# A change to a kernel

A Trainium2 kernel in raw Bass. Each change is traced through the code before it is run; then its result is given, and at the end why.

## The inputs

From the reference program:

~~~python
kernel_name = 'mk_decoder_postln_d1_seqx_r4_be45d5'
~~~

The reference program's inputs, by name, type and shape:

~~~text
x: float32 [16, 256, 256]
ctx_1024: float32 [16, 256, 256]
mask_BxS2_bk0: bool [16, 256]
L0_attn_W_in: float32 [2064, 256]
L0_attn_b_in: float32 [2064]
L0_attn_in_ln_w: float32 [256]
L0_attn_in_ln_b: float32 [256]
L0_attn_W_out: float32 [256, 512]
L0_attn_out_ln_w: float32 [256]
L0_attn_out_ln_b: float32 [256]
L0_attn_smear_factor: float32 [16]
L0_attn_log_scale: float32 [16]
L0_xattn_g1: float32 [256]
L0_xattn_b1: float32 [256]
L0_xattn_g2: float32 [256]
L0_xattn_b2: float32 [256]
L0_xattn_Wq: float32 [256, 1024]
L0_xattn_Wkv: float32 [256, 2048]
L0_xattn_Wout: float32 [1024, 256]
L0_ffn_Wr: float32 [256, 8]
L0_ffn_br: float32 [8]
L0_ffn_W1: float32 [8, 256, 1024]
L0_ffn_b1: float32 [8, 1024]
L0_ffn_W2: float32 [8, 1024, 256]
L0_ffn_b2: float32 [8, 256]
~~~

## The kernel

This version passes the check below. Parts that the changes do not touch are left out, as marked.

~~~python
from contextlib import ExitStack
import numpy as np
import concourse.bass as bass
from concourse import mybir
F32 = mybir.dt.float32
F32R = mybir.dt.float32r
U8 = mybir.dt.uint8
I32 = mybir.dt.int32
U32 = mybir.dt.uint32
ALU = mybir.AluOpType
ACT = mybir.ActivationFunctionType
AX_X = mybir.AxisListType.X
P = 128
B, S, D = 16, 256, 256
TC = S // P
KC = D // P
EPS = 1e-5
HEADS = 16
DH_A = 32
D_EXP = HEADS * DH_A
EC = D_EXP // P
HPC = P // DH_A
W_COLS = 4 * D_EXP + HEADS
# ... lines 24 to 27 left out
N_KEYS = 2 * S
NC = N_KEYS // P
# ... lines 30 to 34 left out
SLOTS = 256
# ... lines 36 to 38 left out
JUNK = SPARE + (N_TILES + 1) * SLOTS
# ... lines 40 to 46 left out
    def __init__(self, sem, per, start=None):
        self.sem, self.per = sem, per
        self.start = per if start is None else start
    def at(self, b, n):
        return b * self.per + (self.start + n)
def decoder_layer(nc, x, ctx_in, mask, w_in_t, w_out_t, wq, wkv, wout, cols, rows, heads_rows, y_bias, wr,
# ... lines 53 to 57 left out
    with stack:
        def sem(name):
            return stack.enter_context(nc.semaphore(name))
        def sig(name, per, start=None):
# ... lines 62 to 68 left out
        with ExitStack() as inner:
            def half(name, shape):
# ... lines 71 to 81 left out
        expert_phase(nc, sem, w1, b1, w2, b2, x2_dram, list_dram, out, ident, gates, slots, counts)
def self_phase(nc, sem, sig, x, w_in_t, w_out_t, wq, wkv, wout, wr, cols, rows, heads_rows, y_bias, x1_dram, list_dram,
               ident, wq_s, wkv_s, wox, wr_s, col, row):
    FILLS = 12
    WO, XT, YP, QP, KP, PP, VP = 0, 2, 3, 4, 6, 8, 10
    LN_OUT, LN_RES, LN_X = 1, 2, 3
    LNS = 3
    PROB_RING, PT_RING = 6, 4
    with ExitStack() as stack:
        def sb(name, shape, dt=F32):
# ... lines 92 to 94 left out
        win = sb("win", [P, KC, W_COLS])
# ... lines 96 to 111 left out
        x_raw = sb("x_raw", [P, TC, D])
        zx = sb("zx", [P, TC, D])
        xn_t = sb("xn_t", [P, KC, S])
# ... lines 115 to 141 left out
        res1 = sb("res1", [P, TC, D])
# ... lines 143 to 147 left out
        proj = [bank(f"proj{i}") for i in range(2)]
# ... lines 149 to 155 left out
        x_loaded, again_loaded = sig("x_loaded", 16), sig("again_loaded", 16, 0)
        parts_loaded = [sig(f"parts_loaded{g}", 16 * 8) for g in range(HPC)]
        x1_stored = sig("x1_stored", 16)
        ln_steps, stats_ready = sig("ln_steps", 4), sig("stats_ready", LNS)
        var_ready, rstd_ready = sig("var_ready", LNS), sig("rstd_ready", LNS)
        zx_ready, x_res_ready, x1_ready = sig("zx_ready", 1), sig("x_res_ready", 1), sig("x1_ready", 1)
        proj_filled = sig("proj_filled", FILLS)
        proj_taken = [sig(f"proj_taken{i}", FILLS // 2) for i in range(2)]
# ... lines 164 to 171 left out
        av_done, gated = sig("av_done", HEADS), sig("gated", 2, 0)
# ... lines 173 to 175 left out
        def _(sp):
            def rows_of(nb):
                return x[nb].rearrange("(c p) d -> p c d", p=P)
            def pass_wait(s, value):
                sp.wait_ge(s.sem, value)
                sp.sem_inc(passed["sp"], 1)
            def spread_parts(b):
                sp.wait_ge(k_split.sem, k_split.at(b, 2))
                for g in range(HPC):
# ... lines 185 to 187 left out
                    sp.wait_ge(score_filled.sem, score_filled.at(b, EC * g + EC))
# ... lines 189 to 191 left out
                    for n in range(2):
                        sp.dma_start(k_parts[3 * DH_A + n * HEADS:3 * DH_A + (n + 1) * HEADS, g, :, :].bitcast(F32),
                                     pos_parts[32 * n:32 * n + HEADS, :].bitcast(F32).unsqueeze(1).broadcast_to([HEADS, EC, S])).then_inc(parts_loaded[g].sem, 16)
            sp.dma_start(x_raw[:], rows_of(0)).then_inc(x_loaded.sem, 16)
            sp.dma_start(col[:], cols).then_inc(in_weights, 16)
            sp.dma_start(row[:], rows.broadcast_to([P, rows.shape[1]])).then_inc(in_weights, 16)
            sp.dma_start(win[:], w_in_t.rearrange("(k p) n -> p k n", p=P)).then_inc(in_weights, 16)
            sp.dma_start(x_again[:], rows_of(0)).then_inc(again_loaded.sem, 16)
            sp.wait_ge(consts, N_CONSTS)
            sp.dma_start(list_dram[0:JUNK, :].rearrange("(p n) a -> p (n a)", p=P), zero_list[:]).then_inc(list_zeroed, 16)
            sp.wait_ge(zx_ready.sem, zx_ready.at(-1, 1))
            sp.dma_start(x_raw[:], rows_of(1)).then_inc(x_loaded.sem, 16)
            sp.wait_ge(consts_v, N_VCONSTS)
            spread_parts(-1)
            sp.dma_start(wkv_s[:], wkv.rearrange("(k p) n -> p k n", p=P)).then_inc(late_weights, 16)
            sp.dma_start(wq_s[:], wq.rearrange("(k p) n -> p k n", p=P)).then_inc(late_weights, 16)
            sp.dma_start(wox[:], wout.rearrange("(m p) n -> p m n", p=P)).then_inc(late_weights, 16)
            sp.dma_start(wr_s[:], wr.rearrange("(k p) n -> p k n", p=P)).then_inc(late_weights, 16)
            with sp.Fori(0, B) as b:
                pass_wait(x_res_ready, x_res_ready.at(b, 1))
                sp.dma_start(x_again[:], rows_of(b)).then_inc(again_loaded.sem, 16)
                pass_wait(x1_ready, x1_ready.at(b, 1))
                sp.dma_start(x1_dram.rearrange("(b c p) d -> b p c d", c=TC, p=P)[b], x1[:]).then_inc(x1_stored.sem, 16)
                pass_wait(zx_ready, zx_ready.at(b, 1))
                sp.dma_start(x_raw[:], rows_of((b + 2) % B)).then_inc(x_loaded.sem, 16)
                spread_parts(b)
            sp.wait_ge(x1_ready.sem, x1_ready.at(B, 1))
            sp.dma_start(x1_dram.rearrange("(b c p) d -> b p c d", c=TC, p=P)[B], x1[:]).then_inc(x1_stored.sem, 16)
            sp.wait_ge(x1_stored.sem, x1_stored.at(B, 16))
            sp.wait_ge(list_zeroed, 16)
            sp.wait_ge(late_weights, N_LATE)
            sp.wait_ge(x_loaded.sem, x_loaded.at(B, 16))
            for g in range(HPC):
                sp.wait_ge(parts_loaded[g].sem, parts_loaded[g].at(B - 1, parts_loaded[g].per))
        @block.gpsimd
        def _(pool):
# ... lines 228 to 234 left out
            pool.affine_select(out=own_rows[:], in_=own_rows[:], compare_op=ALU.not_equal, fill=1.0, base=-3 * DH_A,
                               pattern=[[-1, HPC], [-HPC, EC]], channel_multiplier=1).then_inc(consts, 1)
            pool.wait_ge(consts, 7)
            pool.affine_select(out=own_rows[:], in_=own_rows[:], compare_op=ALU.not_equal, fill=1.0, base=-3 * DH_A - HEADS,
                               pattern=[[-1, HPC], [-HPC, EC]], channel_multiplier=1).then_inc(consts, 1)
# ... lines 240 to 244 left out
            def reciprocal_root(b, ln):
                pool.wait_ge(stats_ready.sem, stats_ready.at(b, ln))
                pool.sem_inc(passed["pool"], 1)
                pool.tensor_scalar(var_eps[:, ln - 1, :], mv[:, ln - 1, :, 1], EPS, None, ALU.add).then_inc(var_ready.sem, 1)
                pool.wait_ge(var_ready.sem, var_ready.at(b, ln))
                pool.tensor_tensor(rstd[:, ln - 1, :], var_eps[:, ln - 1, :], minus_half[:], ALU.pow).then_inc(rstd_ready.sem, 1)
            def low_parts(b):
                for n in range(2):
                    m = slice(2 * n, 2 * n + 2)
                    f = QP + n
                    pool.wait_ge(proj_taken[f % 2].sem, proj_taken[f % 2].at(b, f // 2 + 1))
                    pool.tensor_tensor(q_lo[:, m, :], q_t[:, m, :], q_hi[:, m, :].bitcast(F32), ALU.subtract).then_inc(q_split.sem, 1)
                for n in range(2):
                    m = slice(2 * n, 2 * n + 2)
                    pool.wait_ge(k_hi_ready.sem, k_hi_ready.at(b, n + 1))
                    pool.tensor_tensor(k_lo[:, m, :], k_t[:, m, :], k_hi[:, m, :].bitcast(F32), ALU.subtract).then_inc(k_split.sem, 1)
            def residual(b):
                pool.wait_ge(again_loaded.sem, again_loaded.at(b, 16))
                pool.wait_ge(ln_steps.sem, ln_steps.at(b - 1, 2))
                pool.tensor_tensor(x_res[:], x_again[:], onb.unsqueeze(1).broadcast_to([P, TC, D]), ALU.add).then_inc(x_res_ready.sem, 1)
            for s in (var_ready, rstd_ready):
                pool.sem_inc(s.sem, LN_X - 1)
            pool.sem_inc(x_res_ready.sem, 1)
            reciprocal_root(-1, LN_X)
            pool.wait_ge(in_weights, N_IN)
            low_parts(-1)
            with pool.Fori(0, B) as b:
                residual(b)
                for ln in (LN_OUT, LN_RES, LN_X):
                    reciprocal_root(b, ln)
                low_parts(b)
            residual(B)
            for ln in (LN_OUT, LN_RES):
                reciprocal_root(B, ln)
        @block.scalar
        def _(act):
            act.dma_start(by[:], y_bias).then_inc(in_weights, 16)
            for hh in range(HPC):
                act.dma_start(smls[DH_A * hh:DH_A * (hh + 1), :],
                              heads_rows[hh:hh + 1, 0:2 * EC].broadcast_to([DH_A, 2 * EC])).then_inc(in_weights, 16)
            act.dma_start(wo[:], w_out_t.rearrange("(m p) n -> p m n", p=P)).then_inc(in_weights, 16)
            act.wait_ge(in_weights, N_IN)
            nc.scalar.activation(smear[:], smls[:, 0:EC], ACT.Tanh, scale=0.5).then_inc(consts_a, 1)
            nc.scalar.activation(q_scale[:], smls[:, EC:2 * EC], ACT.Exp, scale=-2.0).then_inc(consts_a, 1)
            act.wait_ge(consts_v, N_VCONSTS)
            def taken(ins, f):
                ins.then_inc(proj_taken[f % 2].sem, 1)
            def filled(b, f):
                act.wait_ge(proj_filled.sem, proj_filled.at(b, f + 1))
# ... lines 294 to 300 left out
            def take_transposed(b, u):
                act.wait_ge(pt_filled.sem, pt_filled.at(b, u + 1))
                act.wait_ge(av_done.sem, av_done.at(b, u - PT_RING + 1))
                nc.scalar.copy(pt[:, u % PT_RING, :], ptb[u % 2][:, 0:3 * P]).then_inc(pt_taken[u % 2].sem, 1)
            def take_xt(b):
# ... lines 306 to 310 left out
            def take_y(b):
                filled(b, YP)
                taken(nc.scalar.activation(gate_tanh[:], proj[YP % 2][0:HEADS, 0:S], ACT.Tanh, bias=half_by[:, 0:1], scale=0.5), YP)
            def take_q(b, n):
# ... lines 315 to 326 left out
            def smear_k(b, n):
                f = KP + n
                filled(b, f)
                for i in range(2):
                    m = 2 * n + i
                    ins = nc.scalar.activation(k_prev[:, m, 1:S + 1], proj[f % 2][:, i * S:(i + 1) * S], ACT.Identity,
                                               bias=bk[:, m:m + 1], scale=smear[:, m:m + 1])
                ins.then_inc(k_prev_ready.sem, 1)
            def high_k(b, n):
                f = KP + n
                act.wait_ge(proj_taken[f % 2].sem, proj_taken[f % 2].at(b, f // 2 + 1))
                nc.scalar.copy(k_hi[:, 2 * n:2 * n + 2, :], k_t[:, 2 * n:2 * n + 2, :]).then_inc(k_hi_ready.sem, 1)
            def tanh_p(b, n):
# ... lines 340 to 347 left out
            def projections(b):
# ... lines 349 to 352 left out
                for n in range(2):
                    smear_k(b, n)
                    high_k(b, n)
                for n in range(2):
                    tanh_p(b, n)
            for s in (exp_ready, *pt_taken):
                act.sem_inc(s.sem, s.per)
            projections(-1)
            steps = {8: [take_xt], 9: [take_y, lambda b: take_q(b, 0)], 10: [lambda b: take_q(b, 1)],
# ... lines 362 to 372 stand in the diff
        def _(dve):
            def apart(signal, value):
                dve.wait_ge(signal.sem, value)
                dve.sem_inc(passed["dve"], 1)
            def filled(b, f):
                dve.wait_ge(proj_filled.sem, proj_filled.at(b, f + 1))
            def taken(ins, f):
                ins.then_inc(proj_taken[f % 2].sem, 1)
# ... lines 381 to 393 left out
            dve.wait_ge(consts_v, 5)
            dve.tensor_scalar(smear[:], smear[:], 0.5, 0.5, ALU.mult, ALU.add)
            dve.tensor_tensor(q_bias[:], bq, q_scale[:], ALU.mult)
            dve.tensor_tensor(k_prev[:, :, 0], unsmear[:], bk, ALU.mult).then_inc(consts_v, 1)
            dve.sem_inc(stats_ready.sem, LN_X - 1)
            dve.sem_inc(ln_steps.sem, ln_steps.per - 1)
            for s in (x1_ready, x1_stored, score_taken, rden_ready, prob_ready):
                dve.sem_inc(s.sem, s.per)
            def stats(b, ln, sources, n):
                for c in range(TC):
                    ins = dve.bn_stats(stat[:, ln - 1, c, :], sources[c])
                ins.then_inc(ln_steps.sem, 1)
                apart(ln_steps, ln_steps.at(b, n))
                for c in range(TC):
                    ins = dve.bn_aggr(mv[:, ln - 1, c, :], stat[:, ln - 1, c, :])
                ins.then_inc(stats_ready.sem, 1)
            def normalise(ln, out, src, c):
                return dve.tensor_scalar(out, src, mv[:, ln - 1, c, 0:1], rstd[:, ln - 1, c:c + 1], ALU.subtract, ALU.mult)
            def x_stats(b):
                dve.wait_ge(x_loaded.sem, x_loaded.at(b, 16))
                stats(b, LN_X, [x_raw[:, c, :] for c in range(TC)], 4)
            def x_normalised(b):
                dve.wait_ge(rstd_ready.sem, rstd_ready.at(b, LN_X))
                for c in range(TC):
                    ins = normalise(LN_X, zx[:, c, :], x_raw[:, c, :], c)
                ins.then_inc(zx_ready.sem, 1)
            def forget_gates(b):
                dve.wait_ge(proj_taken[YP % 2].sem, proj_taken[YP % 2].at(b, YP // 2 + 1))
# ... lines 422 to 425 left out
                for g in range(HPC):
                    dve.wait_ge(parts_loaded[g].sem, parts_loaded[g].at(b - 1, parts_loaded[g].per))
# ... lines 428 to 431 left out
            def take_k(b, n):
# ... lines 433 to 442 left out
            def half_p(b, n):
# ... lines 444 to 450 left out
            def gate(b):
# ... lines 452 to 471 left out
            def one_over_sum(b, u):
                dve.wait_ge(exp_ready.sem, exp_ready.at(b, u + 1))
                dve.reciprocal(rden[:, u, :], den[:, u, :]).then_inc(rden_ready.sem, 1)
            def probabilities(b, u):
                dve.wait_ge(rden_ready.sem, rden_ready.at(b, u + 1))
                slot = prob[:, u % PROB_RING, :]
                for c in range(TC):
                    s = slot[:, 0:P] if c == 0 else slot[:, P:P + S]
                    ins = dve.tensor_scalar(s, s, rden[:, u, c:c + 1], None, ALU.mult)
                ins.then_inc(prob_ready.sem, 1)
            def out_stats(b):
                filled(b, WO + 1)
                stats(b, LN_OUT, [proj[(WO + c) % 2][:, 0:D] for c in range(TC)], 1)
            def residual_sum(b):
                dve.wait_ge(rstd_ready.sem, rstd_ready.at(b, LN_OUT))
                for c in range(TC):
                    taken(dve.scalar_tensor_tensor(out=centred[:, c, :], in0=proj[(WO + c) % 2][:, 0:D],
                                                   scalar=mv[:, LN_OUT - 1, c, 0:1], in1=onw,
                                                   op0=ALU.subtract, op1=ALU.mult), WO + c)
                dve.wait_ge(x_res_ready.sem, x_res_ready.at(b, 1))
                for c in range(TC):
                    f = WO + c
                    dve.wait_ge(proj_taken[f % 2].sem, proj_taken[f % 2].at(b, f // 2 + 1))
                    ins = dve.scalar_tensor_tensor(out=res1[:, c, :], in0=centred[:, c, :], scalar=rstd[:, LN_OUT - 1, c:c + 1],
                                                   in1=x_res[:, c, :], op0=ALU.mult, op1=ALU.add)
                ins.then_inc(ln_steps.sem, 1)
                dve.wait_ge(ln_steps.sem, ln_steps.at(b, 2))
                stats(b, LN_RES, [res1[:, c, :] for c in range(TC)], 3)
            def x1_of(b):
                dve.wait_ge(x1_stored.sem, x1_stored.at(b, 0))
                dve.wait_ge(rstd_ready.sem, rstd_ready.at(b, LN_RES))
                for c in range(TC):
                    ins = normalise(LN_RES, x1[:, c, :], res1[:, c, :], c)
                ins.then_inc(x1_ready.sem, 1)
            x_stats(-1)
            x_normalised(-1)
            forget_gates(-1)
            for n in range(2):
                take_k(-1, n)
            for n in range(2):
                half_p(-1, n)
            steps = {1: [gate], 4: [out_stats], 5: [residual_sum], 6: [x1_of, x_stats], 7: [x_normalised],
# ... lines 514 to 526 stand in the diff
                part(B)
        @block.tensor
        def _(pe):
            pe.wait_ge(consts, N_CONSTS)
            pe.wait_ge(in_weights, N_IN)
            for s, n in ((proj_filled, XT), (proj_taken[0], 1), (proj_taken[1], 1), (score_filled, HEADS),
                         (pt_filled, HEADS), (av_done, HEADS - 1)):
                pe.sem_inc(s.sem, n)
            matmul, transpose = nc.tensor.matmul, nc.tensor.transpose
            def free(b, f):
                pe.wait_ge(proj_taken[f % 2].sem, proj_taken[f % 2].at(b, f // 2))
                return proj[f % 2]
            def in_sbuf(b, f):
                pe.wait_ge(proj_taken[f % 2].sem, proj_taken[f % 2].at(b, f // 2 + 1))
            def full(ins):
                ins.then_inc(proj_filled.sem, 1)
            def project(out, lhs, rhs, chunks):
                for k in range(chunks):
                    ins = matmul(out, lhs(k), rhs(k), start=(k == 0), stop=(k == chunks - 1))
                return ins
            def x_transposed(b):
                bk_ = free(b, XT)
                pe.wait_ge(zx_ready.sem, zx_ready.at(b, 1))
                for k in range(KC):
                    for c in range(TC):
                        ins = transpose(bk_[:, k * S + c * P:k * S + (c + 1) * P], zx[:, c, k * P:(k + 1) * P], ident[:])
                full(ins)
            def project_y(b):
# ... lines 555 to 572 stand in the diff
            def scores(b, u):
                g, m = divmod(u, EC)
                pe.wait_ge(score_taken.sem, score_taken.at(b, u - 1))
                if m == 0:
                    pe.wait_ge(parts_loaded[g].sem, parts_loaded[g].at(b - 1, parts_loaded[g].per))
# ... lines 578 to 581 left out
            def transposes(b, u):
                pe.wait_ge(pt_taken[u % 2].sem, pt_taken[u % 2].at(b, u // 2))
                pe.wait_ge(prob_ready.sem, prob_ready.at(b, u + 1))
                for i in range(3):
                    ins = transpose(ptb[u % 2][:, i * P:(i + 1) * P], prob[:, u % PROB_RING, i * P:(i + 1) * P], ident[:])
                ins.then_inc(pt_filled.sem, 1)
            def values(b, u):
                g, m = divmod(u, EC)
                h = HPC * m + g
                if u == 0:
                    in_sbuf(b - 1, VP)
                    in_sbuf(b - 1, VP + 1)
                if u in (0, 2):
                    pe.wait_ge(gated.sem, gated.at(b, u // 2 + 1))
                pe.wait_ge(pt_taken[u % 2].sem, pt_taken[u % 2].at(b, u // 2 + 1))
                o = av[m // 2][DH_A * g:DH_A * (g + 1), (m % 2) * S:(m % 2 + 1) * S]
# ... lines 598 to 635 stand in the diff
    PROB_RING, PT_RING = 6, 4
    QUADS = HEADS // 4
    with ExitStack() as stack:
# ... lines 639 to 642 left out
        def signal(name, per, start=None):
# ... lines 644 to 646 left out
        before = sb("before", [P, P])
# ... lines 648 to 698 left out
        proj = [bank(f"proj{i}") for i in range(2)]
# ... lines 700 to 709 left out
        ln_steps, stats_ready = signal("ln_steps", 4), signal("stats_ready", LNS)
        var_ready, rstd_ready = signal("var_ready", LNS), signal("rstd_ready", LNS)
        zlat_ready, zctx_ready, x2_ready = signal("zlat_ready", 1), signal("zctx_ready", 1), signal("x2_ready", 1)
        proj_filled = signal("proj_filled", FILLS)
        proj_taken = [signal(f"proj_taken{i}", FILLS // 2) for i in range(2)]
# ... lines 715 to 732 left out
        def _(sp):
            x1_rows, x2_rows = (a.rearrange("(b c p) d -> b p c d", c=TC, p=P) for a in (x1_dram, x2_dram))
            def pass_wait(s, value):
                sp.wait_ge(s.sem, value)
                sp.sem_inc(passed["sp"], 1)
# ... lines 738 to 782 left out
        def _(pool):
# ... lines 784 to 795 left out
            def reciprocal_root(b, ln):
                pool.wait_ge(stats_ready.sem, stats_ready.at(b, ln))
                pool.sem_inc(passed["pool"], 1)
                pool.tensor_scalar(var_eps[:, ln - 1, :], mv[:, ln - 1, :, 1], EPS, None, ALU.add).then_inc(var_ready.sem, 1)
                pool.wait_ge(var_ready.sem, var_ready.at(b, ln))
                pool.tensor_tensor(rstd[:, ln - 1, :], var_eps[:, ln - 1, :], minus_half[:], ALU.pow).then_inc(rstd_ready.sem, 1)
# ... lines 802 to 837 left out
        def _(act):
# ... lines 839 to 847 left out
            def take_transposed(b, w):
                act.wait_ge(pt_filled.sem, pt_filled.at(b, w + 1))
                act.wait_ge(av_done.sem, av_done.at(b, w - PT_RING + 1))
                nc.scalar.copy(pt[:, w % PT_RING, :], ptb[w % 2][:, :]).then_inc(pt_taken[w % 2].sem, 1)
# ... lines 852 to 856 left out
            def take_x2_t(b):
                filled(b, X2T)
                taken(nc.scalar.copy(x2_t[:].rearrange("p k s -> p (k s)"), proj[X2T % 2][:, :]), X2T)
            def gate_margin(b):
# ... lines 861 to 868 left out
            def take_context(b):
                take_keys_t(b, CT, g1, be1, slice(0, S))
            def take_latents(b):
# ... lines 872 to 878 left out
            def high_k(b, f, n):
                high_part(b, f, KQ[f] + n, lambda rows, heads: k_twice[rows, heads, n * S:(n + 1) * S], k_hi_ready)
            def high_q(b, f):
                high_part(b, f, KQ[f] + 2, lambda rows, heads: q_parts[rows, heads, :], q_hi_ready)
            def take_v(b, f, n, half):
                filled(b, f)
                last = (b, 2 * 8) if half == 0 else (b - 1, UNITS)
                act.wait_ge(av_done.sem, av_done.at(*last))
# ... lines 887 to 902 stand in the diff
                        for c in range(TC):
                            exps(b, 2 * i + c)
                    if 2 <= i < HEADS + 2:
                        take_transposed(b, 2 * (i - 2))
# ... lines 907 to 913 left out
        def _(dve):
            def apart(signal, value):
                dve.wait_ge(signal.sem, value)
                dve.sem_inc(passed["dve"], 1)
            def filled(b, f):
                dve.wait_ge(proj_filled.sem, proj_filled.at(b, f + 1))
            def taken(ins, f):
                ins.then_inc(proj_taken[f % 2].sem, 1)
# ... lines 922 to 933 left out
            def stats(b, ln, sources, n):
# ... lines 935 to 943 left out
            def input_stats(b):
# ... lines 945 to 948 left out
            def input_normalised(b):
# ... lines 950 to 956 left out
            def residual_sum(b):
# ... lines 958 to 964 left out
            def x2_of(b):
# ... lines 966 to 987 left out
            def take_v(b, f, n, half):
                filled(b, f)
                last = (b, 2 * 8) if half == 0 else (b - 1, UNITS)
                dve.wait_ge(av_done.sem, av_done.at(*last))
                taken(dve.tensor_copy(vx[:, n, 512 * half:512 * (half + 1)], proj[f % 2][:, :]), f)
# ... lines 993 to 999 left out
            def one_over_sum(b, h):
                dve.wait_ge(exp_ready.sem, exp_ready.at(b, 2 * h + 2))
                dve.reciprocal(rden[:, 2 * h:2 * h + 2], den[:, 2 * h:2 * h + 2]).then_inc(rden_ready.sem, 1)
            def probabilities(b, h):
                dve.wait_ge(rden_ready.sem, rden_ready.at(b, h + 1))
                for u in (2 * h, 2 * h + 1):
                    slot = prob[:, u % PROB_RING, :]
                    ins = dve.tensor_scalar(slot, slot, rden[:, u:u + 1], None, ALU.mult)
                ins.then_inc(prob_ready.sem, 1)
            def take_transposed(b, w):
                dve.wait_ge(pt_filled.sem, pt_filled.at(b, w + 1))
                dve.wait_ge(av_done.sem, av_done.at(b, w - PT_RING + 1))
                dve.tensor_copy(pt[:, w % PT_RING, :], ptb[w % 2][:, :]).then_inc(pt_taken[w % 2].sem, 1)
            def best_two(b):
# ... lines 1014 to 1039 left out
            def list_places(b):
# ... lines 1041 to 1057 left out
                dve.tensor_copy(slot_i[:], slot_f[:].rearrange("p c j -> p (c j)")).then_inc(slot_ready.sem, 1)
                dve.memset(real[:], 1.0)
# ... lines 1060 to 1074 stand in the diff
                        masked_scores(b, 2 * i)
                    if 1 <= i <= HEADS:
                        one_over_sum(b, i - 1)
# ... lines 1078 to 1090 left out
        def _(pe):
            pe.wait_ge(consts, N_CONSTS)
            for s, n in ((proj_filled, CT), (proj_taken[0], CT // 2), (proj_taken[1], CT // 2), (score_filled, UNITS),
                         (pt_filled, UNITS), (av_done, UNITS)):
                pe.sem_inc(s.sem, n)
            matmul, transpose = nc.tensor.matmul, nc.tensor.transpose
            def free(b, f):
                pe.wait_ge(proj_taken[f % 2].sem, proj_taken[f % 2].at(b, f // 2))
                return proj[f % 2]
            def in_sbuf(b, f):
                pe.wait_ge(proj_taken[f % 2].sem, proj_taken[f % 2].at(b, f // 2 + 1))
            def full(ins):
                ins.then_inc(proj_filled.sem, 1)
            def project(out, lhs, rhs, chunks):
                for k in range(chunks):
                    ins = matmul(out, lhs(k), rhs(k), start=(k == 0), stop=(k == chunks - 1))
                return ins
            def transposed(b, f, z, ready, value):
                bk_ = free(b, f)
# ... lines 1110 to 1114 left out
            def context_transposed(b):
                transposed(b, CT, zctx, zctx_ready, zctx_ready.at(b, 1))
            def latents_transposed(b):
                transposed(b, LT, zlat, zlat_ready, zlat_ready.at(b, 1))
            def x2_transposed(b):
                transposed(b, X2T, x2, x2_ready, x2_ready.at(b, 1))
            def chunk_pair(b, f, weights, col0, keys):
                bk_ = free(b, f)
                for i in range(2):
                    m0 = col0 + i * P
                    ins = project(bk_[:, i * S:(i + 1) * S], lambda k: weights[:, k, m0:m0 + P], lambda k: keys_t[:, k, keys], KC)
                full(ins)
            def keys_of(b, f, n):
                if f == 0 and n == 0:
                    in_sbuf(b, LT)
# ... lines 1130 to 1137 stand in the diff
                if c == 0:
                    free(b, WOX)
                    for i in range(2):
                        pe.wait_ge(av_taken[i].sem, av_taken[i].at(b - 1, XC // 2))
                ins = project(proj[WOX % 2][:, c * D:(c + 1) * D], lambda k: ox_t[:, k, c * P:(c + 1) * P], lambda k: wox[:, k, :], XC)
                if c == TC - 1:
                    full(ins)
            def logits(b):
                bk_ = free(b, LOGITS)
                in_sbuf(b, X2T)
                for c in range(TC):
                    ins = project(bk_[:, c * E:(c + 1) * E], lambda k: x2_t[:, k, c * P:(c + 1) * P],
                                  lambda k: wr_s[:, k, :], KC)
                full(ins)
            def prefixes(b):
                bk_ = free(b, PREFIX)
# ... lines 1154 to 1159 left out
            def scores(b, h, c):
                u, m, r = 2 * h + c, h // 2, slice(DH_X * (h % 2), DH_X * (h % 2 + 1))
                pe.wait_ge(score_taken.sem, score_taken.at(b, u - 1))
                if h % 4 == 0 and c == 0:
                    f = h // 4
                    in_sbuf(b - 1, KQ[f] + 1)
                    pe.wait_ge(spread[f].sem, spread[f].at(b - 1, spread[f].per))
# ... lines 1167 to 1179 left out
                                            prob[:, (2 * h + c) % PROB_RING, n * P:(n + 1) * P], ident[:])
                    ins.then_inc(pt_filled.sem, 1)
# ... lines 1182 to 1192 stand in the diff
                    w = 2 * h + half
                    pe.wait_ge(pt_taken[w % 2].sem, pt_taken[w % 2].at(b, w // 2 + 1))
                    for nn in range(2):
                        n = 2 * half + nn
                        ins = matmul(av[m % 2][r, 0:S], vx[:, n, DH_X * h:DH_X * (h + 1)],
                                     pt[:, w % PT_RING, nn * S:(nn + 1) * S], start=(n == 0), stop=(n == NC - 1))
# ... lines 1199 to 1231 stand in the diff
        def sb(name, shape, dt=F32):
            return stack.enter_context(nc.sbuf_tensor(name, shape, dt))
        def bank(name):
            return stack.enter_context(nc.psum_tensor(name, [P, 512], F32))
        def sig(name, per, start=None):
            return Signal(sem(name), per, RING * per if start is None else start)
# ... lines 1238 to 1304 left out
        def _(sp):
            def pass_wait(s, value):
                if not (isinstance(value, int) and value <= 0):
                    sp.wait_ge(s.sem, value)
                    sp.sem_inc(passed["sp"], 1)
            def load(r, i):
                t = r * RING + i
                base = sp.value_load(tile_base[0:1, bass.ds(t, 1)], min_val=0, max_val=JUNK - SLOTS)
# ... lines 1313 to 1358 left out
        def _(pool):
# ... lines 1360 to 1393 left out
            def reciprocal_root(b):
                pool.wait_ge(stats3.sem, stats3.at(b, 1))
                pool.sem_inc(passed["pool"], 1)
                pool.tensor_scalar(var3[:], mv3[:, :, 1], EPS, None, ALU.add).then_inc(var3_ready.sem, 1)
                pool.wait_ge(var3_ready.sem, var3_ready.at(b, 1))
                pool.tensor_tensor(rstd3[:], var3[:], half_e[:], ALU.pow).then_inc(rstd3_ready.sem, 1)
# ... lines 1400 to 1426 left out
        def _(dve):
# ... lines 1428 to 1462 left out
            def take_xt(r, i):
# ... lines 1464 to 1467 left out
            def take_y(r, i):
# ... lines 1469 to 1611 left out
~~~

## The check

Each version is built for the chip and then run in the instruction-level simulator with its race detector on. The run must end, and the outputs must be finite and agree with the reference within bounds. A version can fail by a data race, a semaphore race, a deadlock, NaN or inf, wrong values, a read of memory that it has not written, or a refusal by the build. The simulator fills memory that was never written with NaN and refuses most reads of bytes that still belong to an earlier tile.

## Change 1, to the kernel above

~~~diff
--- before.py
+++ after.py
@@ -362,11 +362,11 @@
                      11: [lambda b: smear_k(b, 0)], 12: [lambda b: high_k(b, 0), lambda b: smear_k(b, 1)],
                      13: [lambda b: high_k(b, 1)], 14: [lambda b: tanh_p(b, 0)], 15: [lambda b: tanh_p(b, 1)]}
             with act.Fori(0, B) as b:
-                for i in range(HEADS + 2):
+                for i in range(HEADS + 3):
                     if i < HEADS:
                         exps(b, i)
-                    if i >= 2:
-                        take_transposed(b, i - 2)
+                    if i >= 3:
+                        take_transposed(b, i - 3)
                     for part in steps.get(i, ()):
                         part(b)
         @block.vector
@@ -514,13 +514,13 @@
                      10: [forget_gates], 12: [lambda b: take_k(b, 0)], 13: [lambda b: take_k(b, 1)],
                      14: [lambda b: half_p(b, 0)], 15: [lambda b: half_p(b, 1)]}
             with dve.Fori(0, B) as b:
-                for i in range(HEADS + 1):
-                    if i >= 1:
-                        one_over_sum(b, i - 1)
+                for i in range(HEADS + 2):
                     if i < HEADS:
                         masked_scores(b, i)
-                    if i >= 1:
-                        probabilities(b, i - 1)
+                    if 1 <= i <= HEADS:
+                        one_over_sum(b, i - 1)
+                    if i >= 2:
+                        probabilities(b, i - 2)
                     for part in steps.get(i, ()):
                         part(b)
             for part in (gate, out_stats, residual_sum, x1_of):
@@ -555,18 +555,13 @@
                 bk_ = free(b, YP)
                 in_sbuf(b, XT)
                 full(project(bk_[0:HEADS, 0:S], lambda k: win[:, k, 4 * D_EXP:W_COLS], lambda k: xn_t[:, k, :], KC))
-            def chunk_pair(b, f, col0):
-                bk_ = free(b, f)
-                for i in range(2):
-                    m0 = col0 + i * P
-                    ins = project(bk_[:, i * S:(i + 1) * S], lambda k: win[:, k, m0:m0 + P], lambda k: xn_t[:, k, :], KC)
-                full(ins)
-            def project_q(b, n):
-                chunk_pair(b, QP + n, 2 * n * P)
-            def project_k(b, n):
-                chunk_pair(b, KP + n, D_EXP + 2 * n * P)
-            def project_p(b, n):
-                chunk_pair(b, PP + n, 3 * D_EXP + 2 * n * P)
+            def chunk(b, f, i, col0):
+                bk_ = free(b, f) if i == 0 else proj[f % 2]
+                ins = project(bk_[:, i * S:(i + 1) * S], lambda k: win[:, k, col0:col0 + P], lambda k: xn_t[:, k, :], KC)
+                if i == 1:
+                    full(ins)
+            def chunks_of(f0, col0):
+                return [lambda b, m=m: chunk(b, f0 + m // 2, m % 2, col0 + m * P) for m in range(EC)]
             def project_v(b, c):
                 bk_ = free(b, VP + c)
                 full(project(bk_[:, :], lambda k: xn_t[:, k, c * P:(c + 1) * P], lambda k: win[:, k, 2 * D_EXP:3 * D_EXP], KC))
@@ -598,38 +593,48 @@
                 dims = slice(DH_A * h, DH_A * (h + 1))
                 matmul(o, v_a[:, 0, dims], pt[:, u % PT_RING, 0:S], start=True, stop=False)
                 matmul(o[:, P:S], v_a[:, 1, dims], pt[:, u % PT_RING, S:S + P], start=False, stop=True).then_inc(av_done.sem, 1)
-            def outputs(b):
-                pe.wait_ge(gated.sem, gated.at(b, 2))
-                for c in range(TC):
+            def output(c):
+                def part(b):
+                    pe.wait_ge(gated.sem, gated.at(b, 2))
                     bk_ = free(b, WO + c)
                     full(project(bk_[:, 0:D], lambda k: gated_t[:, k, c * P:(c + 1) * P], lambda k: wo[:, k, :], EC))
+                return part
             for j in range(2):
                 ins = matmul(av[j][:, :], zeros[:, 0:P], zeros[:, :], start=True, stop=True)
             ins.then_inc(av_done.sem, 1)
             pe.wait_ge(consts_v, N_VCONSTS)
-            order = [x_transposed, project_y] + [lambda b, n=n, f=f: f(b, n) for f in (project_q, project_k, project_p, project_v)
-                                                 for n in range(2)]
-            for part in order:
+            outputs = [output(c) for c in range(TC)]
+            inputs = [x_transposed, project_y, *chunks_of(QP, 0), *chunks_of(KP, D_EXP), *chunks_of(PP, 3 * D_EXP),
+                      lambda b: project_v(b, 0), lambda b: project_v(b, 1)]
+            for part in inputs:
                 part(-1)
-            steps = {3: [outputs], 8: order[0:1], 9: order[1:3], 10: order[3:4], 11: order[4:5], 12: order[5:6],
-                     13: order[6:7], 14: order[7:8], 17: order[8:9], 18: order[9:10]}
+            before_ = {3: outputs[0], 4: inputs[0], 5: inputs[1]}
+            after_ = {3: outputs[1]}
+            for n, part in enumerate(inputs[2:14]):
+                (after_ if n % 3 == 0 else before_)[5 + (2 * n + 2) // 3] = part
+            after_.update({16: inputs[14], 18: inputs[15]})
             with pe.Fori(0, B) as b:
-                for i in range(HEADS + 3):
-                    if i < HEADS:
-                        scores(b, i)
-                    for part in steps.get(i, ()):
-                        part(b)
-                    if 2 <= i < HEADS + 2:
-                        transposes(b, i - 2)
-                    if i >= 3:
-                        values(b, i - 3)
-            outputs(B)
+                scores(b, 0)
+                for i in range(HEADS + 4):
+                    if i in before_:
+                        before_[i](b)
+                    if 3 <= i < HEADS + 3:
+                        transposes(b, i - 3)
+                    if i + 1 < HEADS:
+                        scores(b, i + 1)
+                    if i >= 4:
+                        values(b, i - 4)
+                    if i in after_:
+                        after_[i](b)
+            for part in outputs:
+                part(B)
 def cross_phase(nc, sem, sig, ctx_in, mask, x1_dram, x2_dram, list_dram, ident, wq_s, wkv_s, wox, wr_s, col, row,
                 gates, slots, counts):
     FILLS = 26
-    V1, WOX, X2T, LOGITS, PREFIX, CT, LT = 0, 4, 5, 6, 7, 8, 9
-    KQ = (10, 13, 16, 23)
-    V0 = 19
+    V1 = (0, 2, 3, 6)
+    WOX, X2T, LOGITS, PREFIX, CT, LT = 1, 4, 5, 7, 8, 9
+    KQ = (10, 13, 20, 23)
+    V0 = (16, 17, 18, 19)
     LN_X2, LN_LAT, LN_CTX = 1, 2, 3
     LNS = 3
     UNITS = 2 * HEADS
@@ -887,16 +892,16 @@
                 taken(nc.scalar.copy(vx[:, n, 512 * half:512 * (half + 1)], proj[f % 2][:, :]), f)
             def quad(f):
                 return [lambda b: high_k(b, f, 0), lambda b: high_k(b, f, 1), lambda b: high_q(b, f)]
-            def v_part(base, n, half):
-                return lambda b: take_v(b, base + n, n, half)
+            def v_part(fills, n, half):
+                return lambda b: take_v(b, fills[n], n, half)
             for s in (exp_ready, margin_tanh_ready, pt_taken[0], *av_taken):
                 act.sem_inc(s.sem, s.per)
             act.wait_ge(consts, N_CONSTS)
-            for part in (take_context, take_latents, *quad(0), *quad(1), *quad(2), v_part(V0, 0, 0), v_part(V0, 2, 0), *quad(3)):
+            for part in (take_context, take_latents, *quad(0), *quad(1), v_part(V0, 0, 0), v_part(V0, 2, 0), *quad(2), *quad(3)):
                 part(-1)
-            steps = {0: [v_part(V1, 0, 1)], 1: [v_part(V1, 2, 1)], 5: [take_x2_t], 8: [gate_margin], 10: [take_context, take_latents],
-                     11: quad(0)[0:2], 12: quad(0)[2:3] + quad(1)[0:1], 13: quad(1)[1:3], 14: quad(2)[0:2],
-                     15: quad(2)[2:3] + [v_part(V0, 0, 0)], 16: [v_part(V0, 2, 0)], 18: quad(3)[0:2], 19: quad(3)[2:3]}
+            steps = {0: [v_part(V1, 0, 1)], 4: [v_part(V1, 2, 1)], 5: [take_x2_t], 7: [gate_margin], 8: [take_context],
+                     9: [take_latents, quad(0)[0]], 10: quad(0)[1:3], 11: quad(1)[0:2], 12: [quad(1)[2], v_part(V0, 0, 0)],
+                     13: [v_part(V0, 2, 0)], 14: quad(2)[0:1], 15: quad(2)[1:3], 16: quad(3)[0:2], 17: quad(3)[2:3]}
             with act.Fori(0, B) as b:
                 for i in range(HEADS + 4):
                     if i < HEADS:
@@ -1060,15 +1065,15 @@
                 dve.memset(junk_off[:], 0.0).then_inc(route_steps.sem, 1)
             def quad(f):
                 return [lambda b: low_k(b, f, 0), lambda b: low_k(b, f, 1), lambda b: low_q(b, f)]
-            def v_part(base, n, half):
-                return lambda b: take_v(b, base + n, n, half)
+            def v_part(fills, n, half):
+                return lambda b: take_v(b, fills[n], n, half)
             input_stats(-1)
             input_normalised(-1)
-            for part in (*quad(0), *quad(1), *quad(2), v_part(V0, 1, 0), v_part(V0, 3, 0), *quad(3)):
+            for part in (*quad(0), *quad(1), v_part(V0, 1, 0), v_part(V0, 3, 0), *quad(2), *quad(3)):
                 part(-1)
-            steps = {0: [v_part(V1, 1, 1)], 1: [v_part(V1, 3, 1)], 3: [residual_sum], 4: [x2_of], 5: [input_stats], 6: [input_normalised],
-                     7: [best_two], 9: [list_places], 11: quad(0)[0:2], 12: quad(0)[2:3] + quad(1)[0:1], 13: quad(1)[1:3],
-                     14: quad(2)[0:2], 15: quad(2)[2:3] + [v_part(V0, 1, 0)], 16: [v_part(V0, 3, 0)], 18: quad(3)[0:2], 19: quad(3)[2:3]}
+            steps = {3: [residual_sum, v_part(V1, 1, 1)], 4: [x2_of], 5: [input_stats], 6: [input_normalised, best_two, v_part(V1, 3, 1)],
+                     8: [list_places], 9: quad(0)[0:1], 10: quad(0)[1:3], 11: quad(1)[0:2], 12: quad(1)[2:3],
+                     13: [v_part(V0, 1, 0)], 14: [v_part(V0, 3, 0), quad(2)[0]], 15: quad(2)[1:3], 16: quad(3)[0:2], 17: quad(3)[2:3]}
             with dve.Fori(0, B) as b:
                 for i in range(HEADS + 4):
                     if i < HEADS:
@@ -1130,8 +1135,8 @@
                 chunk_pair(b, KQ[f] + n, wkv_s, 2 * f * P, slice(n * S, (n + 1) * S))
             def queries(b, f):
                 chunk_pair(b, KQ[f] + 2, wq_s, 2 * f * P, slice(S, N_KEYS))
-            def values_of(b, base, n, half):
-                bk_ = free(b, base + n)
+            def values_of(b, fills, n, half):
+                bk_ = free(b, fills[n])
                 full(project(bk_[:, :], lambda k: keys_t[:, k, n * P:(n + 1) * P],
                              lambda k: wkv_s[:, k, INNER + 512 * half:INNER + 512 * (half + 1)], KC))
             def output(b, c):
@@ -1182,11 +1187,11 @@
             def values(b, h):
                 m, r = h // 2, slice(DH_X * (h % 2), DH_X * (h % 2 + 1))
                 if h == 0:
-                    in_sbuf(b - 1, V0 + 2)
-                    in_sbuf(b - 1, V0 + 3)
+                    in_sbuf(b - 1, V0[2])
+                    in_sbuf(b - 1, V0[3])
                 if h == HEADS // 2:
-                    in_sbuf(b, V1 + 2)
-                    in_sbuf(b, V1 + 3)
+                    in_sbuf(b, V1[2])
+                    in_sbuf(b, V1[3])
                 if h % 2 == 0:
                     pe.wait_ge(av_taken[m % 2].sem, av_taken[m % 2].at(b, m // 2))
                 for half in range(2):
@@ -1199,33 +1204,45 @@
                     ins.then_inc(av_done.sem, 1)
             def quad(f):
                 return [lambda b: keys_of(b, f, 0), lambda b: keys_of(b, f, 1), lambda b: queries(b, f)]
-            def v_parts(base, half):
-                return [lambda b, n=n: values_of(b, base, n, half) for n in range(NC)]
-            first, others_, outs = v_parts(V0, 0), v_parts(V1, 1), [lambda b, c=c: output(b, c) for c in range(TC)]
-            for part in (context_transposed, latents_transposed, *quad(0), *quad(1), *quad(2), *first, *quad(3)):
+            def v_parts(fills, half):
+                return [lambda b, n=n: values_of(b, fills, n, half) for n in range(NC)]
+            first, second, outs = v_parts(V0, 0), v_parts(V1, 1), [lambda b, c=c: output(b, c) for c in range(TC)]
+            for part in (context_transposed, latents_transposed, *quad(0), *quad(1), *first, *quad(2), *quad(3)):
                 part(-1)
-            steps = {0: others_[0:2], 1: others_[2:4], 2: outs, 5: [x2_transposed], 6: [logits], 9: [prefixes, context_transposed],
-                     10: [latents_transposed, quad(0)[0]], 11: quad(0)[1:3], 12: quad(1)[0:2], 13: [quad(1)[2], quad(2)[0]],
-                     14: quad(2)[1:3], 15: first[0:2], 16: first[2:4], 17: quad(3)[0:2], 18: quad(3)[2:3]}
+            before_, after_ = {}, {}
+            before_.update({5: x2_transposed, 6: logits, 8: prefixes, 9: latents_transposed})
+            after_.update({0: second[0], 1: outs[0], 2: outs[1], 3: second[1], 4: second[2], 6: second[3], 8: context_transposed})
+            for n, part in enumerate((*quad(0), *quad(1), *first, *quad(2), *quad(3))):
+                (after_ if n % 2 == 0 else before_)[9 + (n + 1) // 2] = part
             with pe.Fori(0, B) as b:
+                for c in range(TC):
+                    scores(b, 0, c)
                 for i in range(HEADS + 3):
-                    if i < HEADS:
-                        for c in range(TC):
-                            scores(b, i, c)
-                    for part in steps.get(i, ())[0:1]:
-                        part(b)
+                    if i in before_:
+                        before_[i](b)
                     if 2 <= i < HEADS + 2:
                         transposes(b, i - 2)
+                    if i + 1 < HEADS:
+                        for c in range(TC):
+                            scores(b, i + 1, c)
                     if i >= 3:
                         values(b, i - 3)
-                    for part in steps.get(i, ())[1:]:
-                        part(b)
-            for i in range(2):
-                pe.wait_ge(proj_taken[i].sem, proj_taken[i].at(B, 0))
-                pe.sem_inc(proj_taken[i].sem, WOX // 2)
-            pe.sem_inc(proj_filled.sem, WOX)
-            for part in (*outs, x2_transposed, logits, prefixes):
+                    if i in after_:
+                        after_[i](b)
+            def skip(f):
+                free(B, f)
+                in_sbuf(B, f - 1) if f > 0 else in_sbuf(B - 1, FILLS - 1)
+                pe.sem_inc(proj_taken[f % 2].sem, 1)
+                pe.sem_inc(proj_filled.sem, 1)
+            skip(V1[0])
+            for part in outs:
                 part(B)
+            skip(V1[1])
+            skip(V1[2])
+            x2_transposed(B)
+            logits(B)
+            skip(V1[3])
+            prefixes(B)
 def expert_phase(nc, sem, w1, b1, w2, b2, x2_dram, list_dram, out, ident, gates, slots, counts):
     y_dram = nc.dram_tensor("expert_rows", (N_TILES * SLOTS, D), F32).ap()
     with ExitStack() as stack:
~~~

### Trace

1. The diff, hunk by hunk.
 - Self ACT loop: `range(HEADS + 3)`, `take_transposed(b, i - 3)`; touches pt, ptb, pt_filled, pt_taken. The ACT `steps` dict is not altered.
 - Self DVE loop: masked_scores first, then one_over_sum(i-1), then probabilities(i-2); touches prob, rden, exp_ready. The `steps` line with `7: [x_normalised]` is not altered.
 - Self PE projections: chunk pairs are split into single `chunk` calls; proj banks, proj_filled.
 - Self PE loop: outputs split in two; new `before_` and `after_` tables; scores lead by one; transposes lag 3, values lag 4.
 - Cross constants: V1, V0 become tuples; WOX, X2T, LOGITS, KQ renumbered.
 - Cross ACT and DVE: new step tables, `fills[n]`.
 - Cross PE: `fills[n]`, new step tables, `skip` in the tail.

2. Self PE chunks. `bk_ = free(b, f) if i == 0 else proj[f % 2]`, and `full` only when `i == 1`. With m = 0..3, fills are f0, f0, f0+1, f0+1. One free and one full per fill remain. Column offsets for Q are 0, 128, 256, 384, as with `2 * n * P + i * P` before. The first half's start=True clears the bank's has_written bits, and the second half's start clears them again, but the first half has finished accumulating by then and its data stay. Closed.

3. Self PE tables. `5 + (2 * n + 2) // 3` for n = 0..11 gives 5, 6, 7, 7, 8, 9, 9, 10, 11, 11, 12, 13, with n = 0, 3, 6, 9 in `after_`. The issue order is: 3-before WO, 3-after WO+1, 4-before XT, 5-before YP, 5-after q0, 6-before q1, 7-before q2, 7-after q3, 8-before k0, 9-before k1, 9-after k2, 10-before k3, 11-before p0, 11-after p1, 12-before p2, 13-before p3, 16-after V0, 18-after V1. Fills remain in ascending order, and no key overwrites another. The numbering closes; the waits remain to be checked.

4. Prologue with b = -1. PE runs the parts of `inputs` in fill order, while ACT runs `projections(-1)` and DVE runs x_normalised(-1), forget_gates, take_k and half_p. No head loop stands between them. x_transposed(-1) waits `zx_ready.at(-1, 1)`, which is -1 + (1 + 1) = 1, met by x_normalised(-1). Closed.

5. First trip, b = 0, PE steps 0 to 3. PE issues scores(0), then scores 1, 2, 3 at steps 0, 1, 2. At step 3 it issues output 0, transposes(0), scores(4), output 1. Can output 0 be reached? It waits `gated.at(0, 2)` = 2, supplied by gate at DVE step 1. DVE step 1 needs early scores, which PE has issued, and early exps, which ACT issues. transposes(0) needs probabilities(0), at DVE step 2. Closed.

6. PE step 4. The first action is `before_[4]`, x_transposed(0): `pe.wait_ge(zx_ready.sem, zx_ready.at(b, 1))` = 0 + 2 = 2. One increment came in the prologue. The second is x_normalised(0), at `7: [x_normalised]` in the DVE table. Could another place increment zx_ready? The printed sem_inc lists on PE, DVE and Pool do not name it, and SP uses `zx_ready.at(-1, 1)` = 1 as leave to overwrite x_raw with `rows_of(1)`, so a spare increment would defeat that guard. The question is whether DVE can reach step 7 while PE stands before transposes(1).

7. ACT under that stop. ACT step 3 performs exps(3), then take_transposed(0), which transposes(0) satisfies. ACT step 4 performs exps(4), then take_transposed(1): `act.wait_ge(pt_filled.sem, pt_filled.at(b, u + 1))` with u = 1. The increment is `ins.then_inc(pt_filled.sem, 1)` in transposes(1), which PE issues in step 4 only after `before_[4]`. ACT therefore stops in step 4, with exps(5) not yet issued.

8. DVE under that stop. DVE step 5 calls masked_scores(5). Its body is left out, but it takes score 5, which PE issues at step 4 after the stopped part. Even without relying on that body, DVE step 6 calls one_over_sum(b, 5): `dve.wait_ge(exp_ready.sem, exp_ready.at(b, u + 1))` with u = 5, hence the sixth exp of this trip, exps(5), which ACT has not issued. The exps body is also left out; its signal is by its use one increment per head, with `s.per` added at the start by ACT. DVE does not pass step 6's one_over_sum, so neither `6: [x1_of, x_stats]` nor `7: [x_normalised]` runs.

9. Closing the circle. PE waits for zx_ready from DVE step 7; DVE waits for exp_ready from ACT step 5; ACT waits for pt_filled from PE step 4 after the waiting instruction. The three queues issue in program order, and no other engine supplies these signals. Before the change, XT stood at `8: order[0:1]`, after scores(8) and after the transposes of earlier steps, so the same DVE table was satisfiable. This is a cycle on every schedule.

10. A second check at PE step 5, as if step 4 had passed. project_y calls `in_sbuf(b, XT)`: proj_taken[0] at (0, 2) = 6 + 2 = 8. The count at the end of the prologue is 1 pre-increment plus fills 2, 4, 6, 8, 10, which is 6; WO makes 7 and XT makes 8. The taker of XT is `8: [take_xt]` on ACT. ACT step 8 first does take_transposed(5), which needs transposes(5), issued by PE at step 8. PE stands at step 5, having issued transposes up to 1. ACT would in fact stop at step 5 on transposes(2). This is a second, independent cycle, through printed waits.

11. Could the order of the hunks hide an ACT or DVE table change? The ACT hunk shows `13: [lambda b: high_k(b, 1)]` as context, and the line `steps = {8: [take_xt], ...` lies directly before that hunk. The DVE hunk begins at `10: [forget_gates]`, and the line with `7: [x_normalised]` lies directly before it. Both stay as printed. Closed against the version.

12. Cross phase, briefly. x2_of is at DVE 4 and x2_transposed is at PE 5-before, by which time scores up to 5 have been issued. input_normalised is at DVE 6 and context_transposed at PE 8-after. latents_transposed comes at 9-before and take_context at ACT 8. keys_of(0, 0) falls at 9-after and take_latents at ACT 9. These leave room, unlike the self tables.
 - The fill order 0 V1[0], 1 WOX, 2 and 3 V1[1:3], 4 X2T, 5 LOGITS, 6 V1[3], 7 PREFIX, 8 CT, 9 LT, 10 to 15 quads 0 and 1, 16 to 19 V0, 20 to 25 the rest follows the PE tables.
 - The tail's `skip` calls run in that same order.
 - None of it is reached.

13. Could a data race or semaphore race come before the stop? Up to PE step 4 of b = 0 the changed accesses in PE's loop are scores run ahead, guarded by `score_taken.at(b, u - 1)`; transposes(0), guarded by prob_ready; and outputs, guarded by gated and `free`. The ring wait in masked_scores is left out, but only heads 0 to 4 are in play and the ring has 6 slots. Nothing printed fails earlier.

14. Weighing. The certain and first fault is the wait in x_transposed at PE step 4 of the first loop trip, with the project_y wait as a second cycle behind it. The forecast is a hang.

Verdict before the run: it deadlocks (chance of passing: 4 in 100).

### Result

The version deadlocked.

~~~text
DeadlockException: Deadlock detected!
simulate(): machine quiescent with 5 timeline(s) still parked — deadlock:
  Core 0: DVE waits for PE, PE waits for DVE.
  The program has branches, so an instruction said to be still to come may never run.
  Core 0: DVE is stuck at I-771 (EventSemaphore, just before kernel.py:468): score_filled (Sem133) is 21 and must be >= 22. PE I-1124 (Matmult, kernel.py:574) adds 1 on each pass of its loop, and PE is stuck in that loop at I-1179; 15 more instructions would add to it.
  Core 0: PE is stuck at I-1179 (RegisterAlu, just before kernel.py:552): proj_taken0 (Sem124) is 6 and must be >= 7. DVE I-699 (TensorTensor, kernel.py:463) adds 1 on each pass of its loop, and DVE is stuck in that loop at I-771; 7 more instructions would add to it.
  Core 0: SP is stuck at I-119 (EventSemaphore, just before kernel.py:214): x1_ready (Sem122) is 1 and must be >= 2. DVE I-826 (TensorScalarPtr, kernel.py:411) would add 1, but comes 34 instructions after I-771, where DVE is stuck; 1 more instruction would add to it.
  Core 0: PL is stuck at I-268 (EventSemaphore, just before kernel.py:248): stats_ready (Sem117) is 4 and must be >= 5. DVE I-763 (BNStatsAggregate, kernel.py:408) adds 1 on each pass of its loop, and DVE is stuck in that loop at I-771; 4 more instructions would add to it.
  Core 0: ACT is stuck at I-404 (RegisterAlu, just before kernel.py:304): pt_filled (Sem138) is 17 and must be >= 18. PE I-1162 (Matmult, kernel.py:581) adds 1 on each pass of its loop, and PE is stuck in that loop at I-1179; 15 more instructions would add to it.
~~~

## Trying a fix

PE waits for proj_taken0 (6, needs 7): free(0, XT) is at(0, 1) = 6 + 1, the release of fill WO by residual_sum at DVE step 5. DVE waits in masked_scores(5) for score_filled 22 = 16 + 6, but scores(5) follows x_transposed in PE step 4. `4: inputs[0]` set this off. Trace step 6 names the same call, but its later zx_ready wait, which needs DVE step 7.

PE may run x_transposed from the start of step 7. take_xt must then run by ACT step 7, so that project_y can precede transposes(5) in step 8. All twelve chunks need a base of 8, which keeps fills ascending and leaves the finer interleaving in place.

~~~diff
--- before.py
+++ after.py
@@ -359,5 +359,5 @@
                 act.sem_inc(s.sem, s.per)
             projections(-1)
-            steps = {8: [take_xt], 9: [take_y, lambda b: take_q(b, 0)], 10: [lambda b: take_q(b, 1)],
+            steps = {7: [take_xt], 9: [take_y, lambda b: take_q(b, 0)], 10: [lambda b: take_q(b, 1)],
                      11: [lambda b: smear_k(b, 0)], 12: [lambda b: high_k(b, 0), lambda b: smear_k(b, 1)],
                      13: [lambda b: high_k(b, 1)], 14: [lambda b: tanh_p(b, 0)], 15: [lambda b: tanh_p(b, 1)]}
@@ -609,8 +609,8 @@
             for part in inputs:
                 part(-1)
-            before_ = {3: outputs[0], 4: inputs[0], 5: inputs[1]}
+            before_ = {3: outputs[0], 7: inputs[0], 8: inputs[1]}
             after_ = {3: outputs[1]}
             for n, part in enumerate(inputs[2:14]):
-                (after_ if n % 3 == 0 else before_)[5 + (2 * n + 2) // 3] = part
+                (after_ if n % 3 == 0 else before_)[8 + (2 * n + 2) // 3] = part
             after_.update({16: inputs[14], 18: inputs[15]})
             with pe.Fori(0, B) as b:
~~~

scores(7) now precedes x_transposed, so DVE can finish step 7. transposes(4) lets ACT take XT in step 7 before project_y in step 8. The chunks end before step 16's transposes, ahead of V in after_ 16 and 18, with no key repeated. Each printed release lies early enough. The risks are left-out waits in take_xt, take_k and half_p, and the cross schedule, which has not yet run but closes on paper. A pass is likely. Chance of passing: 83 in 100.

The patched version passed the check.

The pass confirms that the circle is gone, that all trips finish, and that the cross tables hold; it was a simulator run, not one on a chip. The base 5 to 8 gives up early chunks. take_xt has to run by ACT step 7 only because project_y stands before transposes(5) in PE step 8: by the printed waits, project_y could instead stand in `after_` 8 with the chunks moved. No run tested that hunk alone.

## Why change 1 failed

Each queue runs in program order, and a wait cannot be met by work placed behind it. The rule comes from the code. Before the change, x_transposed stood at PE step 8, behind scores(8), so DVE steps 5 and 7, which release the bank and write zx, could be reached first. A chip would hang too, since these are the kernel's own semaphores; the Trainium skill lists unsatisfiable waits among causes of hangs.

The trace in hindsight. The forecast was right. Steps 6 to 9 decided it: x_transposed at PE step 4 stands before scores(5). Step 6 is false in naming `pe.wait_ge(zx_ready.sem` as the first wait of `before_[4]`; `free(b, XT)` comes first and stops there. Step 9 is false in "PE waits for zx_ready", for the same reason, and in "DVE waits for exp_ready": DVE stops earlier, at score_filled, an edge that step 8 had named. The zx_ready cycle is a real one behind the first. Step 10's "at the end of the prologue ... is 6" is false: the message puts I-699, which adds 1 to proj_taken[0], in the DVE loop ahead of I-771, so one of the six came in trip 0 and the prologue left 5. Its project_y cycle is gone from the patched version, as is the zx_ready one. Step 12's cross tables were not reached in the failing run; the patched version keeps them unchanged, and they passed.

To carry over. When work is moved to an earlier step of one engine's table, list every wait it makes in order, bank-free waits included, and check that each supplier's step does not need something issued after the moved work.
